# A change to a kernel

A Trainium2 kernel in raw Bass. Each change is traced through the code before it is run; then its result is given, and at the end why.

## The inputs

From the reference program:

~~~python
kernel_name = 'mk_conv_preact_d4_conv_nchw192_7a8d68'
~~~

The reference program's inputs, by name, type and shape:

~~~text
x: float32 [16, 192, 32, 32]
L0_conv_ln_w: float32 [192]
L0_conv_ln_b: float32 [192]
L0_conv_w_up: float32 [192, 768]
L0_conv_b_up: float32 [768]
L0_conv_conv_k: float32 [384, 4]
L0_conv_conv_b: float32 [384]
L0_conv_w_q: float32 [384, 384]
L0_conv_w_k: float32 [384, 384]
L0_conv_w_i: float32 [1152, 12]
L0_conv_b_i: float32 [12]
L0_conv_w_f: float32 [1152, 12]
L0_conv_b_f: float32 [12]
L0_conv_skip: float32 [384]
L0_conv_mh_w: float32 [384]
L0_conv_mh_b: float32 [384]
L0_conv_w_down: float32 [384, 192]
L0_conv_b_down: float32 [192]
L0_conv_w_lin: float32 [192, 192]
L0_conv_b_lin: float32 [192]
L0_conv_conv2_w: float32 [192, 192, 3, 3]
L0_conv_conv2_b: float32 [192]
L0_conv_bn_g: float32 [192]
L0_conv_bn_b: float32 [192]
L1_conv_preproj_w: float32 [6, 32]
L1_conv_preproj_b: float32 [6]
L1_conv_enc_w: float32 [2, 6, 3]
L1_conv_q_w: float32 [2, 6, 3]
L1_conv_k_w: float32 [2, 6, 3]
L1_conv_q_proj_w: float32 [4, 6]
L1_conv_q_proj_b: float32 [4]
L1_conv_k_proj_w: float32 [4, 6]
L1_conv_k_proj_b: float32 [4]
L1_conv_ln_gamma: float32 [4]
L1_conv_ln_beta: float32 [4]
L1_conv_raw_tau: float32 []
L1_conv_attn_gate: float32 []
L2_conv_w_off: float32 [18, 192, 3, 3]
L2_conv_b_off: float32 [18]
L2_conv_w_def: float32 [192, 1, 3, 3]
L3_conv_w_in: float32 [510, 192, 1, 1]
L3_conv_w_dw: float32 [1020, 1, 3, 3]
L3_conv_fft_w: float32 [510, 1, 1, 2, 2]
L3_conv_w_out: float32 [192, 510, 1, 1]
~~~

## The kernel

This version passes the check below. Parts that the changes do not touch are left out, as marked.

~~~python
import concourse.bass as bass
import concourse.mybir as mybir
from concourse.alu_op_type import AluOpType as AL
from contextlib import ExitStack
import numpy as np
F32 = mybir.dt.float32
BF16 = mybir.dt.bfloat16
I32 = mybir.dt.int32
ACT = mybir.ActivationFunctionType
AX = mybir.AxisListType
MAGIC = 12582912.0
PW = 37
PACE = 1.0
LATE = 0
NE = ("pe", "dve", "act", "pool", "sp")
class Tok:
    __slots__ = ("eng", "used", "sem", "val", "dma")
    def __init__(self, eng, dma=False):
        self.eng, self.used, self.dma = eng, False, dma
        self.sem = self.val = None
class Queues:
    def __init__(self, nc, ctx):
        self.nc, self.ctx = nc, ctx
        self.q = {e: [] for e in NE}
        self.sems = {}
        self.ring = {"sp": 24, "pool": 24, "act": 8}
        self.nd = {"sp": 0, "pool": 0, "act": 0}
        self.last = {}
    def __call__(self, eng, fn, *waits):
        t = Tok(eng)
        self.q[eng].append((fn, self._mark(waits), t))
        return t
    def _mark(self, waits):
        out = []
        for w in waits:
            if w is None:
                continue
            if isinstance(w, (list, tuple)):
                out += self._mark(w)
            else:
                w.used = True
                out.append(w)
        return out
    def dma(self, eng, fn, *waits):
        i = self.nd[eng] % self.ring[eng]
        self.nd[eng] += 1
        t = Tok(eng, True)
        t.used = True
        key = (eng, i)
        prev = self.last.get(key)
        t.sem, t.val = key, (prev.val if prev else 0) + 16
        self.last[key] = t
        self.q[eng].append((fn, self._mark((waits, prev)), t))
        return t
    def fence(self, eng, *waits):
        self.q[eng].append((None, self._mark(waits), Tok(eng)))
    def tail(self):
        out = list(self.last.values())
        for e in NE[:4]:
            for fn, _, t in reversed(self.q[e]):
                if fn is not None and not t.dma:
                    out.append(t)
                    break
        return out
    def number(self):
        for e in NE:
            n = k = 0
            for _, _, t in self.q[e]:
                if t.used and not t.dma:
                    if n == 12000:
                        n, k = 0, k + 1
                    n += 1
                    t.sem, t.val = (e, "c", k), n
        keys = {t.sem for e in NE for _, _, t in self.q[e] if t.sem}
        for key in sorted(keys, key=str):
            self.sems[key] = self.ctx.enter_context(self.nc.semaphore("s_" + "_".join(map(str, key))))
    def play(self, e, eng):
        seen = {}
        for fn, waits, t in self.q[e]:
            need = {}
            for w in waits:
                if w.val > max(seen.get(w.sem, 0), need.get(w.sem, 0)):
                    need[w.sem] = w.val
            for s, v in need.items():
                eng.wait_ge(self.sems[s], v)
                seen[s] = v
            if fn is None:
                continue
            ins = fn(eng)
            if t.used:
                ins.then_inc(self.sems[t.sem], 16 if t.dma else 1)
class Scalar:
    SETS = {ACT.Exp: "natural_log_exp_and_others", ACT.Ln: "natural_log_exp_and_others", ACT.Tanh: "silu_and_others",
            ACT.Sin: "silu_and_others", ACT.Silu: "silu_and_others", ACT.Gelu: "gelu_and_others"}
    def __init__(self, eng):
        self.eng, self.set = eng, None
    def activation(self, out, in_, func, **kw):
        want = self.SETS.get(func, self.set)
        if want != self.set:
            self.set = want
            self.eng.preload_act_table_set(want)
        return self.eng.activation(out, in_, func, **kw)
    def dma_start(self, out, in_):
        return self.eng.dma_start(out, in_)
    def wait_ge(self, sem, val):
        return self.eng.wait_ge(sem, val)
def shape_constants():
    c, t_ = {}, {}
    g = np.zeros((96, 96), np.float32)
    for i in range(96):
        g[i, i // 6 * 6:i // 6 * 6 + 6] = 1 / 6
    c["GA"] = g
    c["ONE"] = np.full((96, 96), 1 / 192, np.float32)
    c["ID"] = np.eye(128, dtype=np.float32)
    es = np.zeros((76, 3, 128), np.float32)
    for h in range(12):
        for part in range(3):
            es[32 * part + h, h // 4, 32 * (h % 4):32 * (h % 4) + 32] = 1
    t_["ES"] = es
    s, t = np.meshgrid(np.arange(128), np.arange(128), indexing="ij")
    t_["MK"] = np.tile(np.where(s <= t, 0, -1e30).astype(np.float32), (1, 4))
    v = np.zeros((128, 5), np.float32)
    v[:, 0], v[:, 1], v[:, 2], v[:, 3] = 1e-5, 1.0, 1e-6, 1e-18
    c["CV"] = v
    return c, {n: t_[n] for n in ("MK", "ES")}
def shape_constants2():
    c = {}
    bits = np.array([[i >> (5 - w) & 1 for w in range(6)] for i in range(64)])
    eps = np.array([[1] + [1 - 2 * (e >> (4 - w) & 1) for w in range(5)] for e in range(32)])
    m = np.zeros((64, 64), np.float32)
    cs, sn = [1, 0, -1, 0], [0, 1, 0, -1]
    for i in range(64):
        for e in range(32):
            k = int((eps[e] * bits[i]).sum()) % 4
            m[i, e], m[i, 32 + e] = cs[k] / 32, sn[k] / 32
    c["QM"] = np.concatenate([m, m], 1)
    p = np.zeros((64, 64), np.float32)
    for i in range(64):
        j = i
        for w in range(6):
            t = (w + 1) % 6
            if j >> (5 - w) & 1:
                j ^= 1 << (5 - t)
        p[j, i] = 1
    c["QP"] = p
    c["QPT"] = p.T.copy()
    c["QB"] = np.tile(bits[:, None, :].astype(np.float32), (1, 6, 1))
    zs = 1.0 - 2.0 * bits
    c["QZ"] = np.concatenate([zs, zs]).T.astype(np.float32)
    ph = np.zeros((128, 3, 2, 128), np.float32)
    for half in range(2):
        for h in range(6):
            o, r = 64 * (h % 2), 64 * half
            for e in range(32):
                ph[r + 6 * h:r + 6 * h + 6, h // 2, half, o + e] = 0.25 * eps[e]
                ph[r + 6 * h:r + 6 * h + 6, h // 2, half, o + 32 + e] = 0.25 * eps[e]
                ph[r + 36, h // 2, half, o + e] = 0.25
    c["PH"] = ph
    g = np.zeros((96, 96), np.float32)
    for i in range(96):
        g[i, i // 6 * 6:i // 6 * 6 + 6] = 1 / 6
    c["GA"] = g
    c["ID"] = np.eye(128, dtype=np.float32)
    c["I2"] = np.concatenate([np.eye(64), np.eye(64)]).astype(np.float32)
    v = np.zeros((128, 4), np.float32)
    v[:, 0], v[:, 1], v[:, 2], v[:, 3] = 1e-5, 1.0, 1e-6, 1e-18
    c["CV"] = v
    b36, b48, c36, c48, e1 = (np.zeros(n, np.float32) for n in ((128, 128), (128, 128), (36, 128), (48, 128), (128, 1)))
    for o in (0, 64):
        for i in range(36):
            b36[o + i, o + i // 6 * 6:o + i // 6 * 6 + 6] = 0.2
        for i in range(48):
            b48[o + i, o + i // 4 * 4:o + i // 4 * 4 + 4] = 0.25
        e1[o + 36] = 1
    c["B36"], c["B48"], c["E1"] = b36, b48, e1
    c["C6"] = (np.eye(6) - 1 / 6).astype(np.float32)
    c["C4"] = (np.eye(4) - 1 / 4).astype(np.float32)
    for o in (0, 64):
        c36[:, o:o + 36] = np.eye(36) - b36[0:36, 0:36] / 0.2 / 6
        c48[:, o:o + 48] = np.eye(48) - b48[0:48, 0:48]
    c["C36"], c["C48"] = c36, c48
    qp, kp = [0, 0, 1, 0, 2, 1], [0, 1, 0, 2, 0, 1]
    sel = np.zeros((128, 2, 2, 96), np.float32)
    vec = np.zeros((96, 10), np.float32)
    for gq in range(2):
        for j in range(3):
            h = 3 * gq + j
            for side in range(2):
                part = kp if side else qp
                base = 24 * side + 4 * h
                for d in range(4):
                    for e in range(6):
                        r = 32 * j + 6 * d + e
                        sel[base + d, side, gq, r] = 1
                        vec[r, 5 * side] = 1
                        vec[r, 5 * side + 3], vec[r, 5 * side + 4] = part[e] >= 1, part[e] >= 2
                for e in range(3):
                    rk, rq = 32 * j + 24 + e, 32 * j + 27 + e
                    own, other = (rk, rq) if side else (rq, rk)
                    sel[64 + base:68 + base, side, gq, own] = 1
                    vec[own, 5 * side + 1] = -1
                    vec[own, 5 * side + 3], vec[own, 5 * side + 4] = e >= 1, e >= 2
                    vec[other, 5 * side + 2] = 1
    c["SL"], c["SV"] = sel.reshape(128, 4, 96), vec
    p = np.arange(128)[:, None, None]
    blk = np.arange(8)[None, :, None]
    k = np.arange(9)[None, None, :]
    c["BY"] = (4 * blk + p // 32 + k // 3 - 1 + np.zeros((128, 8, 9))).astype(np.float32)
    c["BX"] = (p % 32 + k % 3 - 1 + np.zeros((128, 8, 9))).astype(np.float32)
    return c
def pack(parts):
    at, where = 0, {}
    for n, a in parts.items():
        w = int(np.prod(a.shape[1:]))
        where[n] = (at, a.shape)
        at += w
    out = np.zeros((128, at), np.float32)
    for n, a in parts.items():
        o = where[n][0]
        out[:a.shape[0], o:o + int(np.prod(a.shape[1:]))] = a.reshape(a.shape[0], -1)
    return out, where
def views(tile, where):
    out = {}
    for n, (o, s) in where.items():
        v = tile[0:s[0], o:o + int(np.prod(s[1:]))]
        if len(s) == 3:
            v = v.rearrange("p (a b) -> p a b", a=s[1])
        elif len(s) == 4:
            v = v.rearrange("p (a b c) -> p a b c", a=s[1], b=s[2])
        out[n] = v
    return out
class Banks:
    def __init__(self, tiles):
        self.t, self.free, self.i, self.held = tiles, [[] for _ in tiles], 0, set()
    def take(self):
        while self.i in self.held:
            self.i = (self.i + 1) % len(self.t)
        i = self.i
        self.i = (i + 1) % len(self.t)
        return i
    def hold(self, i=None):
        i = self.take() if i is None else i
        self.held.add(i)
        return i
    def drop(self, *banks):
        self.held -= set(banks)
    def pair(self):
        n = len(self.t)
        while self.i % 2 or self.i + 1 >= n or {self.i, self.i + 1} & self.held:
            self.i = (self.i + 1) % n
        i = self.i
        self.i = (i + 2) % n
        return i
def bc(ap, n):
    return ap.unsqueeze(len(ap.shape)).to_broadcast(list(ap.shape) + [n])
def group_norm(Q, B, C, S, x, out, wx, wout):
    t = []
    for k in range(2):
        for h in range(2):
            t.append(Q("dve", lambda e, k=k, h=h: e.bn_stats(S["st"][:, k, h, :], x[:, k, 512 * h:512 * h + 512]), wx, S["free"]))
    yield
    a = [Q("dve", lambda e, k=k: e.bn_aggr(S["mv"][:, k, :], S["st"][:, k, :, :]), t) for k in range(2)]
    yield
    i = B.hold()
    ps = B.t[i]
    m1 = Q("pe", lambda e: e.matmul(ps[0:96, 0:2], C["GA"], S["mv"][:, :, 0], start=True, stop=True), a, B.free[i])
    yield
    gm = Q("dve", lambda e: e.tensor_copy(S["gm"], ps[0:96, 0:2]), m1, S["free"])
    d = Q("dve", lambda e: e.tensor_tensor(S["d"], S["mv"][:, :, 0], S["gm"], AL.subtract), gm, a)
    d2 = Q("dve", lambda e: e.tensor_tensor(S["d"], S["d"], S["d"], AL.mult), d)
    v = Q("dve", lambda e: e.tensor_tensor(S["v"], S["d"], S["mv"][:, :, 1], AL.add), d2)
    yield
    m2 = Q("pe", lambda e: e.matmul(ps[0:96, 8:10], C["GA"], S["v"], start=True, stop=True), v, gm)
    yield
    l = Q("act", lambda e: e.activation(S["r"], ps[0:96, 8:10], ACT.Ln, bias=C["CV"][0:96, 0:1]), m2, S["free"])
    B.free[i] = [l]
    B.drop(i)
    r = Q("act", lambda e: e.activation(S["r"], S["r"], ACT.Exp, scale=-0.5), l)
    yield
    o = [Q("dve", lambda e, k=k: e.tensor_scalar(out[:, k, :], x[:, k, :], S["gm"][:, k:k + 1], S["r"][:, k:k + 1], AL.subtract, AL.mult), r, wout)
         for k in range(2)]
    S["free"] = o
    return o
class Arena:
    def __init__(self, tile, at=0):
        self.tile, self.at, self.top = tile, at, 0
# ... lines 287 to 299 left out
def gn_scratch(ar):
    sm = ar([96, 16])
    return {"st": ar([96, 2, 2, 6]), "mv": sm[:, 0:4].rearrange("p (a b) -> p a b", a=2), "gm": sm[:, 4:6], "d": sm[:, 6:8],
            "v": sm[:, 8:10], "r": sm[:, 10:12], "free": []}
class Lag:
    def __init__(self, n):
        self.n, self.q = n, []
    def push(self, fn):
        self.q.append(fn)
        if len(self.q) > self.n:
            self.q.pop(0)()
    def flush(self):
        while self.q:
            self.q.pop(0)()
def weave(*live):
    pos = [0.0] * len(live)
    alive = list(range(len(live)))
    while alive:
        j = min(alive, key=lambda q: pos[q])
        try:
            pos[j] += (next(live[j][0]) or 1.0) / live[j][1]
        except StopIteration:
            alive.remove(j)
def abreast(*gens):
    alive = list(gens)
    while alive:
        for g in list(alive):
            try:
                next(g)
            except StopIteration:
                alive.remove(g)
        yield
def paced(g, n):
    for _ in g:
        yield n
def run(g):
    for _ in g:
        pass
def H(h):
    return slice(512 * h, 512 * h + 512)
class Layer0:
    def __init__(self, Q, ar, banks, stats, dram, wl, cl):
        self.Q, self.B, self.stats, self.dram = Q, Banks(banks), stats, dram
        wt, ct = ar([128, dram["WA"].shape[1]]), ar([128, dram["CA"].shape[1]])
        W, C = self.W, self.C = views(wt, wl), views(ct, cl)
        B = self.B
# ... lines 346 to 350 left out
        self.S = gn_scratch(ar)
# ... lines 352 to 379 left out
        self.f = {}
        tw = Q.dma("sp", lambda e: e.dma_start(wt, dram["WA"]))
        tc = Q.dma("act", lambda e: e.dma_start(ct, dram["CA"]))
        qq, kk = self.qq, self.kk
        mk, es = self.zs[0][:, 0, 0:512], self.zs[0][0:76, 1, 0:384]
        tm = [Q.dma("act", lambda e: e.dma_start(mk, dram["CT"][:, 0:512])), Q.dma("act", lambda e: e.dma_start(es, dram["CT"][0:76, 512:896]))]
        gw = self.zs[0][:, 2, 0:216]
        GW = {nm: gw[:, 108 * n:108 * n + 108].rearrange("p (a b) -> p a b", a=9) for n, nm in enumerate(("WI", "WF"))}
        tm.append(Q.dma("act", lambda e: e.dma_start(gw, dram["WT"][:, 0:216])))
        tq = Q.dma("act", lambda e: e.dma_start(qq[:, 0:3, 0:384], dram["WT"][:, 216:1368].rearrange("p (a b) -> p a b", a=3)))
        tk = Q.dma("act", lambda e: e.dma_start(kk[:, 0:3, 0:384], dram["WT"][:, 1368:2520].rearrange("p (a b) -> p a b", a=3)))
        z0 = [Q("pool", lambda e, v=v, c=c: e.memset(v, c)) for v, c in
              ((wg, 0.0), (self.xin[:, :, 0:3], 0.0), (self.yp, 0.0), (self.v1[0], 1.0), (self.v1[1], 1.0), (self.mp, 0.0),
# ... lines 393 to 420 left out
    def ahead(self, b):
        Q, f, p = self.Q, self.f, b % 2
        xn = self.xn[p]
        lx = Q.dma("sp", lambda e: e.dma_start(xn, self.dram["x"][b].rearrange("(k p) n -> p k n", k=2)), f.get(f"xn{p}"))
        yield
        yield
        f[f"gn{p}"] = yield from group_norm(Q, self.B, self.C, self.S, xn, xn, [lx, self.ready], None)
# ... lines 428 to 729 left out
    def conv(self, b):
# ... lines 731 to 752 left out
        f["yp"] = [yot[-1]]
        st = Q.dma("sp", lambda e: e.dma_start(self.dram["y"][b].rearrange("(k p) n -> p k n", k=2), yo), yot)
        f["yo"] = [st, self.ss]
        self.stored.append(st)
    def scan(self, b, NB):
        yield from self.project(b)
        g = self.ahead(b + 1) if b + 1 < NB else iter(())
        for n, _ in enumerate(self.chunks(b)):
            yield
            if n > 7:
                next(g, None)
        run(g)
# ... lines 765 to 779 left out
def host_a(i):
    n = lambda k: np.asarray(i["L0_conv_" + k])
    row = lambda a, p: np.ascontiguousarray(a.reshape(-1, p, *a.shape[1:]).swapaxes(0, 1))
    w = {"WU": row(n("w_up"), 96), "LNW": row(n("ln_w"), 96), "LNB": row(n("ln_b"), 96), "BU": row(n("b_up"), 128),
         "CK": row(n("conv_k"), 128), "CB": row(n("conv_b"), 128), "WQ": row(n("w_q"), 128), "WK": row(n("w_k"), 128),
         "BI": n("b_i")[:, None], "BF": n("b_f")[:, None],
         "SK": row(n("skip"), 128), "MW": row(n("mh_w"), 128), "MB": row(n("mh_b"), 128), "WD": row(n("w_down"), 128),
         "BD": row(n("b_down"), 96), "WL": row(n("w_lin"), 96), "BL": row(n("b_lin"), 96),
         "C2": row(n("conv2_w").transpose(1, 2, 3, 0).reshape(192, 9 * 192), 96), "C2B": row(n("conv2_b"), 96),
         "BG": row(n("bn_g"), 96), "BB": row(n("bn_b"), 96)}
    t = {"WI": row(n("w_i"), 128), "WF": row(n("w_f"), 128), "QT": row(n("w_q").T, 128), "KT": row(n("w_k").T, 128)}
    return w, t
def host_b(i):
# ... lines 793 to 795 left out
    def twice(v):
        out = np.zeros((128, 1), v.dtype)
        out[0:len(v), 0] = out[64:64 + len(v), 0] = v
        return out
    q = np.stack([a["enc_w"], a["q_w"], a["k_w"]])
    w = {"AN": rep(q.transpose(3, 0, 1, 2).reshape(3, 36), 64), "PRE": np.tile(a["preproj_w"], (1, 3)),
         "PB": np.tile(a["preproj_b"], 6)[:, None],
         "JQ": a["q_proj_w"], "JK": a["k_proj_w"],
         "JB": np.concatenate([np.tile(a["q_proj_b"], 6), np.tile(a["k_proj_b"], 6)])[:, None],
         "LG": twice(np.tile(a["ln_gamma"], 12)), "LB": twice(np.tile(a["ln_beta"], 12)),
# ... lines 806 to 814 left out
    def pairs(v):
        v = np.concatenate([v, np.zeros((2, *v.shape[1:]), v.dtype)])
        return np.ascontiguousarray(v.reshape(4, 64, 2, -1).transpose(2, 1, 0, 3).reshape(128, 4, -1))
# ... lines 818 to 830 left out
def prepare(Q, ar, tmp, B, dram, wl, cl, tl):
    wt, ct = ar([128, dram["WB"].shape[1]]), ar([128, dram["CB"].shape[1]])
    W, C = views(wt, wl), views(ct, cl)
    TW = views(tmp([128, dram["WS"].shape[1]]), tl)
    tw = Q.dma("sp", lambda e: e.dma_start(wt, dram["WB"]))
    tc = Q.dma("sp", lambda e: e.dma_start(ct, dram["CB"]))
    base = tmp.at
    tt_ = TW["WIN"]
    ts = Q.dma("sp", lambda e: e.dma_start(tmp.tile[:, base - dram["WS"].shape[1]:base], dram["WS"]))
    P = {"W": W, "C": C}
    out = [tw, tc]
    def mm(lhsT, rhs, m, n, *w):
        i = B.take()
        ps = B.t[i]
        t = Q("pe", lambda e: e.matmul(ps[0:m, 0:n], lhsT, rhs, start=True, stop=True), tw, tc, B.free[i], *w)
        return i, ps[0:m, 0:n], t
    def dve(fn, *w):
        return Q("dve", fn, *w)
# ... lines 849 to 862 left out
    def tt(o, a, b, op, *w):
        return dve(lambda e: e.tensor_tensor(o, a, b, op), *w)
# ... lines 865 to 900 left out
    KR, KI = kr[0], ki[0]
# ... lines 902 to 974 left out
def norm_exp(Q, C, ap, ps, col, scale, w, wo, rows):
    t = Q("act", lambda e: e.activation(ap, ps, ACT.Ln, bias=C["CV"][0:rows, col:col + 1], scale=scale), w, wo)
    return t, Q("act", lambda e: e.activation(ap, ap, ACT.Exp, scale=-0.5), t)
class Layer1:
    def __init__(self, Q, ar, P, banks):
        self.Q, self.P, self.B = Q, P, Banks(banks)
        self.S = gn_scratch(ar)
# ... lines 982 to 1013 left out
    def run(self, x, wx, hooks):
# ... lines 1015 to 1083 left out
        for p in range(3):
# ... lines 1085 to 1087 left out
            for hh in range(2):
                for sd in range(2):
# ... lines 1090 to 1101 left out
                    def back(p=p, hh=hh, sd=sd, sqt=sqt, ns=ns):
                        for h in range(2):
                            t = Q("pe", lambda e, h=h: e.matmul(z[64 * h:64 * h + 64, :], P["ZT"][:, 2 * (2 * p + hh) + sd, :], self.sq[ns[h]],
                                  start=p == 0 and hh == 0 and sd == 0, stop=p == 2 and hh == 1 and sd == 1), sqt, B.free[zb])
                            f[f"p{ns[h]}"] = t
                        zt.append(t)
# ... lines 1108 to 1198 left out
                        def back(t=t, n=n, tb=tb, m=m, hd=hd, o=o, ob=ob, last=last):
                            w = Q("pe", lambda e: e.matmul(o[64 * m:64 * m + 64, :], self.va[:, tb, 64 * hd:64 * hd + 64], self.p[n], start=tb == 0, stop=tb == 7), t, vt, B.free[ob])
                            f[f"p{n}"] = w
                            if n >= 4:
                                f[f"r{n - 4}"] = w
                            last.append(w)
# ... lines 1205 to 1219 left out
        def finish(g):
            nf, key = nfs[g]
            t = Q("act", lambda e: e.activation(nf, nf, ACT.Exp, scale=-1.0), lt[g])
            t = Q("dve", lambda e: e.tensor_tensor(fq[:, g, :], fq[:, g, :], nf, AL.mult), t, lt[g])
            f[key] = t
            t = Q("dve", lambda e: e.scalar_tensor_tensor(fq[:, g, :], fq[:, g, :], W["AG"], x[:, g, :], AL.mult, AL.add), t, gn)
            hooks[g](t)
            out.append(t)
# ... lines 1228 to 1247 left out
    def wide(self, i):
        return self.wides[i // 2][:, :]
class Layer2:
    NG = 6
    def __init__(self, Q, ar, sh, P, banks, imgs, izero):
        self.Q, self.P, self.B, self.imgs = Q, P, Banks(banks), imgs
        self.S = gn_scratch(ar)
# ... lines 1255 to 1271 left out
    def run(self, x, wx, shared):
# ... lines 1273 to 1277 left out
        H = (slice(0, 512), slice(512, 1024))
# ... lines 1279 to 1296 left out
        for r in range(4):
            for cy in range(2):
                for cx in range(2):
                    dst = i4[r + 2 - cy:r + 31 - cy:4, 2 - cx:34 - cx, 2 * cy + cx, :].rearrange("b w c -> w b c")
                    dm.append(Q.dma("sp", lambda e, dst=dst, r=r: e.dma_start(dst, self.xt[32 * r:32 * r + 32, :, :]), xtt, f[f"img{self.b % 2}"]))
        f["xt"] = dm
        i = B.take()
# ... lines 1304 to 1347 left out
        def weigh(c, gts):
            tk = self.tk[c % 2]
            t = Q("dve", lambda e: e.tensor_tensor(tk, tk, W["WDF"], AL.mult), gts)
            for n in (4, 2, 1):
                t = Q("pool", lambda e, n=n: e.tensor_tensor(tk[:, 0:n, :], tk[:, 0:n, :], tk[:, n:2 * n, :], AL.add), t)
            return Q("pool", lambda e: e.tensor_tensor(tk[:, 0, :], tk[:, 0, :], tk[:, 8, :], AL.add), t)
# ... lines 1354 to 1367 left out
        def gather(n):
            m = self.n % self.NG
            self.n += 1
            gb = self.g[m]
            gds.append((m, Q.dma("pool", lambda e: e.indirect_dma_start(gb, None, img, bass.IndirectOffsetOnAxis(ap=ii[:, n:n + 1], axis=0)), it, dm, f.get(f"g{m}"))))
        def corner(n):
            m, gd = gds[n]
            cts.append(Q("act", lambda e, gb=self.g[m], tk=self.tk[n // 9 % 2]: e.activation(tk[:, n % 9, :], gb[:, 0:192], ACT.Copy, scale=self.w4[:, 0, n:n + 1]), gd, wt, f.get(f"tk{n // 9 % 2}")))
# ... lines 1376 to 1383 left out
        for c in range(8):
            tk = self.tk[c % 2]
            gts = []
            for k in range(9):
# ... lines 1388 to 1395 left out
                if n + self.NG < 72:
                    gather(n + self.NG)
                if k == 1 and pgts:
                    wt_ = weigh(c - 1, pgts)
                if k == 7 and c:
                    bk = back(c - 1, wt_)
                if k > 6:
# ... lines 1403 to 1415 left out
class Layer3:
    def __init__(self, Q, ar, sh, P, banks, dram, pad, zeroed):
        self.Q, self.P, self.B, self.dram = Q, P, Banks(banks), dram
        self.S = gn_scratch(ar)
# ... lines 1420 to 1431 left out
    def run(self, x, wx, b):
        Q, P, B, C, W, f = self.Q, self.P, self.B, self.P["C"], self.P["W"], self.f
        xg, ss, xf = self.xg, self.ss, self.xf
        H = (slice(0, 512), slice(512, 1024))
# ... lines 1436 to 1473 left out
        def product(J, held, ga):
            for h, (i, t) in enumerate(held):
                m = Q("dve", lambda e, ps=B.t[i], J=J, h=h: e.tensor_tensor(self.gg[:, J, H[h]], ps[:, :], self.ac[:, H[h]], AL.mult), t, ga, f.get("gg"))
                B.free[i] = [m]
                B.drop(i)
                ggt.append(m)
            f["ac"] = [m, ggt[-2]]
# ... lines 1481 to 1508 left out
            def filters(dgm=dgm):
                for h in range(2):
                    i = B.hold()
                    ps = B.t[i]
                    for tap in range(6):
                        r0 = 16 * h + 2 * (tap // 3)
                        t = Q("pe", lambda e, ps=ps, tap=tap, r0=r0: e.matmul(ps[:, :], dgm[:, tap, :], h4[:, r0:r0 + 16, tap % 3:tap % 3 + 32],
                              start=tap == 0, stop=tap == 5), hws[1], dg, B.free[i])
                        if tap % 2:
                            yield
                    held.append((i, t))
            def taps(J=J):
                for tap in range(9):
                    dy, dx = tap // 3, tap % 3
                    if tap:
                        t = Q("dve", lambda e, a=a, J=J, dy=dy, dx=dx, tap=tap: e.scalar_tensor_tensor(a, h3[:, dy:dy + 32, dx:dx + 32], W["DA"][:, J, tap:tap + 1], a, AL.mult, AL.add), t)
                    else:
                        t = Q("dve", lambda e, a=a, J=J: e.tensor_scalar(a, h3[:, 0:32, 0:32], W["DA"][:, J, 0:1], None, AL.mult), hws[0], f.get("ac"))
                    yield
                f["hp0"] = t
# ... lines 1529 to 1552 left out
        self.fin = out
        self.out = [Q.dma("sp", lambda e, b=b: e.dma_start(self.dram["out"][b].rearrange("(k p) n -> p k n", k=2), x), out)]
def build(nc, dram, NB, lay, debug=()):
    with ExitStack() as ctx:
        arena = ctx.enter_context(nc.sbuf_tensor("arena", [128, 52100], F32))
        wide = [ctx.enter_context(nc.psum_tensor(f"ps{i}", [128, 1024], F32)) for i in range(4)]
        banks = [wide[i // 2][:, 512 * (i % 2):512 * (i % 2) + 512] for i in range(8)]
        Q = Queues(nc, ctx)
# ... lines 1561 to 1584 left out
        for im in range(2):
            for r in range(0, PW * PW, 128):
                n = min(128, PW * PW - r)
                iz.append(Q.dma("sp", lambda e, im=im, r=r, n=n: e.dma_start(dram["img"][im][r:r + n, :], zr[0:n, :]), z))
        tail = Q.tail()
        for e in NE:
# ... lines 1591 to 1606 left out
        def fetch(b, w):
            if b < NB:
                ld[b] = [Q.dma("sp", lambda e: e.dma_start(yb, img(dram["y"], b)), w),
                         Q.dma("sp", lambda e: e.dma_start(half, img(dram["x"], b)[:, 1, :]), w)]
        def fetch0(b, w):
            if b < NB:
                ld[b].append(Q.dma("sp", lambda e: e.dma_start(x0[:, 0, :], img(dram["x"], b)[:, 0, :]), w))
        def affine(b):
            if b < NB:
                pre[b] = []
                for k in range(2):
                    t = Q("dve", lambda e, k=k: e.tensor_scalar(yb[:, k, :], yb[:, k, :], bn[:, k, 2:3], bn[:, k, 3:4], AL.mult, AL.add), ld[b][0], bnt)
                    pre[b].append(Q("dve", lambda e, k=k: e.scalar_tensor_tensor(yb[:, k, :], yb[:, k, :], 0.01, yb[:, k, :], AL.mult, AL.max), t))
        def add0(b):
            if b < NB:
                wx[b] = [Q("dve", lambda e: e.tensor_tensor(x0[:, 0, :], x0[:, 0, :], yb[:, 0, :], AL.add), pre[b], ld[b][2])]
        def add1(b, w):
            if b < NB:
                wx[b].append(Q("dve", lambda e: e.tensor_tensor(x0[:, 1, :], half, yb[:, 1, :], AL.add), pre[b], ld[b][1], w))
                L1.f["xg"] = L1.f["ts1"] = wx[b]
        def keep(b, g, w):
            passed[b].append(Q.dma("sp", lambda e: e.dma_start(img(dram["y"], b)[:, g, :], L1.fq[:, g, :]), w))
            L1.f["fq"] = passed[b]
        def first(b):
            def half0(w):
                affine(b + 1)
                keep(b, 0, w)
                fetch0(b + 1, w)
            def half1(w):
                keep(b, 1, w)
                add1(b + 1, w)
            yield from L1.run(x0, wx[b], (half0, half1, lambda w: fetch(b + 1, w), lambda: add0(b + 1)))
        def second():
            free = []
            for b in range(NB):
                w = Q.dma("sp", lambda e, b=b: e.dma_start(xb[1], img(dram["y"], b)), passed[b], free)
                for _ in range(4):
                    yield
                yield from L2.run(xb[1], w, L3.fin)
                yield from L3.run(xb[1], L2.out, b)
                free = L3.out
        def some(g, n):
            for _, v in zip(range(n), g):
                yield v
# ... lines 1651 to 1656 left out
        for step in range(NB + 1):
# ... lines 1658 to 1664 left out
            for d in debug:
                if step == d[0]:
                    Q.dma("sp", lambda e, d=d: e.dma_start(dram[d[1]], d[2](locals() | {"xb": xb, "L1": L1, "L2": L2, "L3": L3, "P": P})), Q.tail())
        Q.number()
        with nc.Block() as block:
            @block.tensor
            def _(eng):
                Q.play("pe", eng)
            @block.vector
            def _(eng):
                Q.play("dve", eng)
            @block.scalar
            def _(eng):
                Q.play("act", Scalar(eng))
            @block.gpsimd
            def _(eng):
                Q.play("pool", eng)
            @block.sync
            def _(eng):
                Q.play("sp", eng)
                for t in Q.last.values():
                    eng.wait_ge(Q.sems[t.sem], t.val)
NX = 2
def layout(i, NB):
    wa, wt = host_a(i)
    wb, ws = host_b(i)
    arr, lay = {}, {}
    ca, ct = shape_constants()
    for n, p in (("WA", wa), ("WT", wt), ("CA", ca), ("CT", ct), ("WB", wb), ("CB", shape_constants2()), ("WS", ws)):
        arr[n], lay[n] = pack(p)
    arr["x"] = np.ascontiguousarray(np.asarray(i["x"])[:NB].reshape(NB, 192, 1024))
    return arr, lay
def kernel(**inputs):
# ... lines 1698 to 1700 left out
    NB = 16
    nc = _bacc.Bacc("TRN2", target_bir_lowering=False, num_devices=1)
    arrays, lay = layout(inputs, NB)
    dram = {n: nc.dram_tensor(n, a.shape, mybir.dt.from_np(a.dtype), kind="ExternalInput").ap() for n, a in arrays.items()}
    dram["out"] = nc.dram_tensor("out", (NB, 192, 1024), F32, kind="ExternalOutput").ap()
    dram["y"] = nc.dram_tensor("y", [NB, 192, 1024], F32).ap()
    dram["img"] = [nc.dram_tensor(f"img{i}", [PW * PW, 768], F32).ap() for i in range(2)]
# ... lines 1708 to 1711 left out
~~~

## The check

Each version is built for the chip and then run in the instruction-level simulator with its race detector on. The run must end, and the outputs must be finite and agree with the reference within bounds. A version can fail by a data race, a semaphore race, a deadlock, NaN or inf, wrong values, a read of memory that it has not written, or a refusal by the build. The simulator fills memory that was never written with NaN and refuses most reads of bytes that still belong to an earlier tile.

## Change 1, to the kernel above

~~~diff
--- before.py
+++ after.py
@@ -79,6 +79,7 @@
         for fn, waits, t in self.q[e]:
             need = {}
             for w in waits:
+                if e=="act" and w.eng==e and not w.dma: continue
                 if w.val > max(seen.get(w.sem, 0), need.get(w.sem, 0)):
                     need[w.sem] = w.val
             for s, v in need.items():
~~~

### Trace

1. The single hunk is in `Queues.play`: `if e=="act" and w.eng==e and not w.dma: continue`. On the ScalarE queue it skips every wait whose token comes from a compute instruction on ScalarE. It touches the `wait_ge` calls on the semaphores keyed `("act", "c", k)`, and the SBUF buffers that one activation writes and a later one reads, in the printed lines: `S["r"]` in `group_norm`, `ap` in `norm_exp`, `nf` in `finish`. No shape, bank, index or allocation changes.

2. Which waits survive? A token from `Queues.dma` has `dma=True`, so waits on `tc`, `tm`, `tq`, `tk` stay. Waits on `pe`, `dve` and `pool` tokens have `w.eng != "act"` and stay. The other four queues never meet the condition, so a VectorE wait on an `act` token is still emitted.

3. Do the semaphore counts move? `_mark` still sets `w.used = True`, `number` still gives values 1, 2, 3, and `ins.then_inc(self.sems[t.sem], 16 if t.dma else 1)` still fires. Each counting semaphore has one incrementing engine, and the values match the passing version. Only waits were removed, so no new cycle can form, and no wait can be met by different increments than before.

4. Does `seen` go stale? It is local to one call of `play` and is set only where a wait is emitted. For ScalarE the keys `("act", "c", k)` are simply never entered. No surviving wait is suppressed by the skip.

5. First trip of `group_norm`, reached through `ahead`: `yield from group_norm(Q, self.B, self.C, self.S, xn, xn, [lx, self.ready], None)`. `gn_scratch` sets `"r": sm[:, 10:12]`, 96 partitions by 2 fp32 columns, 8 bytes a partition. The writer is
`l = Q("act", lambda e: e.activation(S["r"], ps[0:96, 8:10], ACT.Ln, ...), m2, S["free"])`.
Its waits are `m2` (TensorE) and `S["free"]` (empty on the first trip, VectorE tokens `o` afterwards). Both stay.

6. The reader is `r = Q("act", lambda e: e.activation(S["r"], S["r"], ACT.Exp, scale=-0.5), l)`. Its only wait is `l`, with `eng == "act"` and `dma` false. Before the change, if `l` carried value n, `play` emitted `wait_ge(sem, n)` between the two. After the change `need` is empty and the Exp issues with no wait, although `l` still increments to n.

7. Does anything else stand between them? Between the two `Q` calls are only `B.free[i] = [l]` and `B.drop(i)`, with no `yield`, so `weave` and `abreast` cannot insert another instruction. `Scalar.SETS` maps both `ACT.Ln` and `ACT.Exp` to `"natural_log_exp_and_others"`, so `want == self.set` at the Exp and no table load is issued. The two activations are adjacent on the queue.

8. Does queue order cover the read? The Trainium skill, "PSUM — Partial Sum Buffer", states that the ScalarE queue is strict FIFO, which fixes issue order only. The Trainium skill, "ScalarE: Activation LUTs", states that back-to-back activations overlap by about 93 ns. The Trainium skill, "VectorE: DVE Perf Modes", reports stale reads between consecutive same-engine instructions without a semaphore, including a ScalarE accumulator output used as the next scale, and says the compiler treats a same-engine read-after-write as needing a semaphore. So the Ln write of `S["r"]` and the Exp read of it are unordered.

9. Middle and last trips: batch 7 and batch 15 run the same two lines on the same 8 bytes. `S["free"]` guards only the Ln write against the previous VectorE readers. The pair lacks its wait on every trip.

10. Remaining places. `norm_exp` has the same shape: Ln into `ap`, then `e.activation(ap, ap, ACT.Exp, scale=-0.5), t)` whose only wait `t` is dropped. In `finish`, the Exp on `nf` waits on `lt[g]`, whose producer is left out. In `corner`, `gd` is a DMA token and stays. A DMA issued from ScalarE would also lose waits on ScalarE compute tokens; the printed `Q.dma("act", ...)` calls pass none.

11. The bodies of `project`, `chunks`, `conv`, `prepare` and parts of `__init__`, `run` and `build` are left out, so an earlier ScalarE pair cannot be traced.

12. Weighing. No operand, instruction or space changes, steps 3 and 4 close deadlock and semaphore faults, and the arithmetic is unchanged. The unordered read-after-write on `S["r"]` from steps 6 to 8 exists on every schedule and is met in the first `group_norm`. NaN or wrong values would be only a possible consequence of that stale read and rank below it. The race detector should report a data race in SBUF between the Ln and Exp activations.

Verdict before the run: it fails with a data race (chance of passing: 5 in 100).

### Result

The version failed with a data race.

~~~text
RaceCondition: Single-core race (core 0)
READ(arena) without proper synchronization with prior op WRITE(arena) which is Activation instruction #7, but this READ is only synchronized with Activation instructions through #0.
Prior Instruction I-46452 : ACT Activation out=[dt.float32@arena_set+9547:[[52100, 96], [1, 2]]] in=[dt.float32@ps2_set+8:[[1024, 96], [1, 2]], dt.float32@arena_set+8630:[[52100, 96], [1, 1]], 1, 0] func=ActivationFunctionType.Ln  update:S[s_act_c_0]++1
Current Instruction I-46453 : ACT Activation out=[dt.float32@arena_set+9547:[[52100, 96], [1, 2]]] in=[dt.float32@arena_set+9547:[[52100, 96], [1, 2]], 0, -0.5, 0] func=ActivationFunctionType.Exp  update:S[s_act_c_0]++1
~~~

## Trying a fix

Steps 6 to 8 found this fault. Prior I-46452 is the Ln, Activation #7; current I-46453 is the Exp, synchronized only through #0. The added `continue` must skip only implied waits; `play` also serves `norm_exp` and `finish`.

~~~diff
--- before.py
+++ after.py
@@ -77,8 +77,13 @@
     def play(self, e, eng):
         seen = {}
+        deps = {t: ws for q in self.q.values() for _, ws, t in q}
         for fn, waits, t in self.q[e]:
             need = {}
+            if e == "act":
+                for u in waits:
+                    for v in deps.get(u, ()) if u.eng != e else ():
+                        if v.eng == e and not v.dma:
+                            seen[v.sem] = max(seen.get(v.sem, 0), v.val)
             for w in waits:
-                if e=="act" and w.eng==e and not w.dma: continue
                 if w.val > max(seen.get(w.sem, 0), need.get(w.sem, 0)):
                     need[w.sem] = w.val
~~~

The Exp waits on `l` alone, and no wait on another engine counts `l`, so its `wait_ge` returns. A ScalarE wait now disappears only when a token from another engine, waited on by this or an earlier ScalarE entry, itself waited for that count. The order is then kept through that engine. The risk is that the race detector does not carry order through a second engine; the passing kernel already seems to rely on such chains, so this weighs little. No count or space changes. Chance of passing: 90 in 100.

The patched version passed the check.

The pass bears out the missing Ln-to-Exp wait, and the check found no other fault in the patched version. It does not show that change 1 had only this one, since the `norm_exp` pair had lost its wait too; the patched version was not run on a chip. The patch cures the fault. It looks only at the direct waits of a token from another engine, so it also gives back a removal that only a longer chain of waits would cover. How many waits it still drops is not shown. The forecast's "disappears only when" is too narrow: the original `seen` test also drops waits already emitted. Its "no wait on another engine counts `l`" is false: through `B.free[i] = [l]` a later TensorE matmul into that bank waits on `l`. That matmul is queued after the Exp, so no ScalarE entry up to the Exp can have waited on it, and the wait on `l` still returns. The printed lines show no other place to mend.

## Why change 1 failed

The rule comes from the message: a read needs a properly synchronized order after the write, even on one engine, here ScalarE. Before the change, the `wait_ge` on `l` gave that order. The VectorE page cited in step 8 reports stale same-engine reads on trn2, a ScalarE accumulator output used as the next scale among them. A chip would likely be harmed; this exact pair was not run there.

The trace in hindsight. Steps 6 to 8 decided it, and they hold.

The consecutive instruction ids confirm step 7, and the access pattern confirms step 5's 96 by 2 fp32 shape. Step 11's doubt about left-out lines is settled only this far: no other pair was reported first, and the patched version passed. Step 12's "first `group_norm`" rested on those left-out lines; #7 makes it likely. In the patched version the wait in the `norm_exp` pair of step 10 is emitted again, since `t` is the only wait of that Exp. Step 10's `lt[g]` producer remains unprinted.

To carry over. When a change drops same-engine waits on ScalarE or VectorE, find each instruction that reads what an earlier one on that engine wrote and check whether a remaining wait, its own or an earlier one on the queue, still orders it after that write, directly or through another engine; FIFO issue alone does not.
